# Transformer block: self-attention, cross-attention and gated feed-forward in fp32

A Trainium2 kernel in Tile, and a series of changes to it. Each change is traced through the code, then its result is given.

The kernel adds self-attention, cross-attention and a gated feed-forward to `x`; its sizes are S = 1024, D = 256, B = 2 and NPAIR = 8, so NT = 8, HP = 2, SH = 4, NU = 16 and SA = 128. In the self-attention loop over `p`, with n = p % 8 inside a unit, TensorE writes scores, VectorE takes maxima, ScalarE takes exponentials, DMAs exchange the statistics of the two key halves, GpSimd scales the members, VectorE transposes them, and `self_values` multiplies by V in the two sum banks at n = 3 and 4 and at n = 7 and 0. Projections for the next unit come from `work` in the two `mm` banks, and normalization steps come from `side`; past the first seven steps `run_work` is called at n = 1, 2, 5 and 6. The copies that empty these banks wait in `stores` and are issued by `flush(stores)`, as a rule in the next step, while output additions wait in `adds`, one of which is issued per step, apart from the first two of each `out_rounds`, which `then` issues. Tile orders the accesses that different engines make to each tile and hands a bank on only when every access of its earlier tile is done.

## The inputs

The reference program's inputs, by name, type and shape:

~~~text
x: float32 [2, 1024, 256]
ctx_768: float32 [2, 154, 192]
L0_xattn_ln1_g: float32 [256]
L0_xattn_ln1_b: float32 [256]
L0_xattn_ln2_g: float32 [256]
L0_xattn_ln2_b: float32 [256]
L0_xattn_ln3_g: float32 [256]
L0_xattn_ln3_b: float32 [256]
L0_xattn_sa_wq: float32 [256, 1024]
L0_xattn_sa_wk: float32 [256, 1024]
L0_xattn_sa_wv: float32 [256, 1024]
L0_xattn_sa_wo: float32 [1024, 256]
L0_xattn_sa_bo: float32 [256]
L0_xattn_ca_wq: float32 [256, 1024]
L0_xattn_ca_wk: float32 [192, 1024]
L0_xattn_ca_wv: float32 [192, 1024]
L0_xattn_ca_wo: float32 [1024, 256]
L0_xattn_ca_bo: float32 [256]
L0_xattn_ff_w1: float32 [256, 2048]
L0_xattn_ff_b1: float32 [2048]
L0_xattn_ff_w2: float32 [1024, 256]
L0_xattn_ff_b2: float32 [256]
~~~

## The kernel

This version passes the check below. Parts that the changes do not touch are left out, as marked.

~~~python
from contextlib import ExitStack
import concourse.bass as bass
import concourse.tile as tile
from concourse import mybir
from concourse.masks import make_identity
from concourse._compat import with_exitstack
F32 = mybir.dt.float32
AF = mybir.ActivationFunctionType
ALU = mybir.AluOpType
AX = mybir.AxisListType
P = 128
EPS = 1e-5
@with_exitstack
def tile_transformer_block(ctx: ExitStack, tc: tile.TileContext, a: dict, out: bass.AP):
    nc = tc.nc
    x, cond = a["x"], a["ctx_768"]
    w = {k[len("L0_xattn_"):]: v for k, v in a.items() if k.startswith("L0_xattn_")}
    B, S, D = x.shape
    T, DC = cond.shape[1:]
    DA = w["sa_wq"].shape[1]
    DF = w["ff_w2"].shape[0]
    DH = 64
    NPAIR = DA // (2 * DH)
    NQ = 4
    HP = NPAIR // NQ
    NT = S // P
    GT = 4
    NG = NT // GT
    NC = D // P
    HR = P // 2
    NH = D // HR
    CC = DC // 2
    KP = T // 2
    KB = 32
    NB = -(-T // KB)
    VC = 2 * P
    HB = 512
    QG = 2 * KB
    TP = NB * KB
    NM = P // QG
    QH = S // 2
    GH = QH // QG
    NK = HB // KB
    TG = HB // T
    NF = DF // P
    SH = GH // 2
    TF = 2
    LAG = SH // 2
    scale = DH ** -0.5
    const = ctx.enter_context(tc.tile_pool(name="const", bufs=1))
    one = ctx.enter_context(tc.tile_pool(name="one", bufs=1))
    wpool = ctx.enter_context(tc.tile_pool(name="w", bufs=1))
    p2 = ctx.enter_context(tc.tile_pool(name="p2", bufs=2))
    small = ctx.enter_context(tc.tile_pool(name="small", bufs=4))
    pt_ = ctx.enter_context(tc.tile_pool(name="pt", bufs=2))
    pp_ = ctx.enter_context(tc.tile_pool(name="pp", bufs=7))
    ps_m = ctx.enter_context(tc.tile_pool(name="ps_m", bufs=2, space=bass.MemoryType.PSUM))
    ps_o = ctx.enter_context(tc.tile_pool(name="ps_o", bufs=2, space=bass.MemoryType.PSUM))
    dram = ctx.enter_context(tc.tile_pool(name="dram", bufs=1, space=bass.MemoryType.DRAM))
    scored = ExitStack()
    ps_s = scored.enter_context(tc.tile_pool(name="ps_s", bufs=2, space=bass.MemoryType.PSUM))
    def mm_tile(name):
        return ps_m.tile([P, HB], F32, tag="mm", name=name)
    def sum_tile(name):
        return ps_o.tile([P, HB], F32, tag="po", name=name)
    xt = {
        (b, g): const.tile([P, GT, D], F32, tag=f"x{b}{g}", name=f"x{b}{g}")
        for b in range(B) for g in range(NG)
    }
    def load_x(queue, b, t):
        queue.dma_start(
            out=xt[b, t // GT][:, t % GT:t % GT + 2, :],
            in_=x[b, t * P:(t + 2) * P, :].rearrange("(t p) d -> p t d", p=P),
        )
# ... lines 75 to 78 left out
    cols = const.tile([P, n_rows], F32, tag="cols", name="cols")
# ... lines 80 to 86 left out
    rows = pp_.tile([n_rows - n_cols, P], F32, tag="P", name="rows")
# ... lines 88 to 97 left out
    def load_bias(n):
        bias[n] = one.tile([P, D], F32, tag="bias", name=n)
        nc.sync.dma_start(out=bias[n], in_=w[n].partition_broadcast(P))
    def load_rows(pool, tag, name, src, p, queue=nc.sync):
        c = src.shape[0] // p
        t = pool.tile([p, c, src.shape[1]], F32, tag=tag, name=name)
        queue.dma_start(out=t, in_=src.rearrange("(c p) f -> p c f", p=p))
        return t
    def load_slice(name, c0, n, p):
# ... lines 107 to 109 left out
        t = wpool.tile(
# ... lines 111 to 115 left out
    def load_weights(kind, pr, what):
        if kind == "sa" or what == "q":
            wsl[kind, pr, what] = load_slice(f"{kind}_w{what}", pr * P, P, HR)
        elif pr % 2 == 0:
            wsl[kind, pr, what] = load_slice(f"{kind}_w{what}", pr * P, VC, CC)
    def load_ahead_parts():
        def tile_of_x(t):
            nc.sync.dma_start(
                out=xt[B - 1, t // GT][:, t % GT, :], in_=x[B - 1, t * P:(t + 1) * P, :])
        tiles = [lambda t=t: tile_of_x(t) for t in tile_order("sa")]
        slots = [u * 2 * SH + n for u in range(1, 3) for n in (0, 1, 4, 5)]
        return dict(zip(slots, tiles))
    def load_out(kind, b, g):
        t = wo[kind, b, g] = p2.tile([P, HP, D], F32, tag="wo", name=f"{kind}_wo{b}_{g}")
        c0 = g * HP * P
        nc.sync.dma_start(
            out=t, in_=w[f"{kind}_wo"][c0:c0 + HP * P, :].rearrange("(i p) d -> p i d", p=P))
# ... lines 133 to 140 left out
    for b in range(B):
        cn.append(pp_.tile([KP, 2, DC], F32, tag="P", name=f"cn{b}"))
        nc.sync.dma_start(out=cn[b], in_=cond[b].rearrange("(t p) d -> p t d", p=KP))
    load_bias("sa_bo")
    power = const.tile([P, 2], F32, tag="power", name="power")
    nc.gpsimd.memset(power, -0.5)
    ident = const.tile([P, P], F32, tag="ident", name="ident")
    make_identity(nc, ident)
    ctxT = const.tile([CC, 2, B * TP], F32, tag="ctxT", name="ctxT")
    nc.gpsimd.memset(ctxT, 0.0)
    kT = const.tile([P, NPAIR, B * TP], F32, tag="kT", name="kT")
    def together(*pieces):
        dones = [piece() for piece in pieces]
        return lambda: [done() for done in dones]
    def turn_rows():
        pt = spare["bank"]("p_rows")
        nc.tensor.transpose(
            pt[:, :n_rows - n_cols], rows, ident[:n_rows - n_cols, :n_rows - n_cols]
        )
        return lambda: nc.scalar.copy(cols[:, n_cols:], pt[:, :n_rows - n_cols])
# ... lines 161 to 171 left out
    ends = const.tile([P, DA // 2], F32, tag="ends", name="ends")
# ... lines 173 to 175 left out
    def norm_pieces(kind, b, first=False):
# ... lines 177 to 181 left out
        def stats(t):
            if t == 0:
                st["hT"] = hT[kind, b] = p2.tile(
                    [P, nh, NC * S // nh], F32, tag="hT", name=f"hT_{ln}_{b}")
            if t % 2 == 0:
                st["mv", t] = small.tile([P, 2, 2], F32, tag="mv", name=f"mv_{ln}_{b}_{t}")
            s6 = small.tile([P, 6], F32, tag="st", name=f"st_{ln}_{b}_{t}")
            nc.vector.bn_stats(s6, xt[b, order[t] // GT][:, order[t] % GT, :])
            nc.vector.bn_aggr(st["mv", t // 2 * 2][:, t % 2, :], s6)
        def deviation(t):
            mv = st["mv", t]
            var = small.tile([P, 2], F32, tag="var", name=f"var_{ln}_{b}_{t}")
# ... lines 194 to 196 left out
            rstd = small.tile([P, 2], F32, tag="rstd", name=f"rstd_{ln}_{b}_{t}")
            nc.gpsimd.tensor_tensor(rstd, var, power, ALU.pow)
            st["rstd", t] = rstd
        def normalize(t):
            rstd = st["rstd", t]
            off = small.tile([P, 2], F32, tag="off", name=f"off_{ln}_{b}_{t}")
# ... lines 203 to 206 left out
            xn = pool.tile([P, nh, 2, D // nh], F32, tag=tag, name=f"xn_{ln}_{b}_{t}")
# ... lines 208 to 245 left out
    def tile_order(kind):
        if kind == "ff":
            return list(range(NT))
        return [t for i in range(NT // 2) for t in (i, NT // 2 + i)]
    def narrow(kind, b):
        return kind == "sa" or kind == "ca" and b < B - 1
    def add_biases(kind, b):
        bo = {"sa": "sa_bo", "ca": "ca_bo", "ff": "ff_b2"}[kind]
        def add(t):
            xs = xt[b, t // GT][:, t % GT, :]
            nc.gpsimd.tensor_tensor(xs, xs, bias[bo], ALU.add)
        later.extend(lambda t=t: add(t) for t in range(NT))
        if b == B - 1 and kind != "ff":
            later.append(lambda: load_bias({"sa": "ca_bo", "ca": "ff_b2"}[kind]))
    def norm_beside(kind, b):
        after = {"sa": None, "ca": "sa", "ff": "ca"}[kind]
        stats, deviation, normalize, turn = norm_pieces(kind, b)
        n = 1 if narrow(kind, b) else 2
        lag = {}
        for fns, first in ((turn, 3), (stats, 0), (deviation, 1), (normalize, 2)):
            for i, fn in enumerate(fns):
                t = i if fns is stats else 2 * i + 1
                lag.setdefault(first + t // n, []).append((fn, fns is turn))
        for k in range(NT // n + 3):
            tiles = tile_order(kind)[k * n:(k + 1) * n]
            needs = [(after, b, half, t) for half in range(NQ) for t in tiles if after]
            def step(fns):
                done = [fn() for fn, _ in fns]
                return next((fn for fn in done if fn), None)
            parts = [lag[k]]
            if kind == "ca" and b == B - 1 or kind == "ff" and b < B - 1:
                parts = [[f for f in lag[k] if f[1] == turns] for turns in (True, False)]
            for fns in parts:
                if fns:
                    side.append(
                        (any(turns for _, turns in fns), needs, lambda fns=fns: step(fns)))
        if not narrow(kind, b):
            side.append((False, (), lambda: add_biases(kind, b)))
    def two_banks(name):
        return [mm_tile(f"{name}_{r}") for r in range(2)]
    def project_both(pq, wt, h, m, t0=0, n=S // 2, at=0):
        for c in range(NH):
            for f in range(0, P, m):
                for r in range(2):
                    own = slice(r * HR, (r + 1) * HR)
                    nc.tensor.matmul(
                        pq[r][f:f + m, at:at + n], lhsT=wt[own, c, f:f + m],
                        rhs=h[own, c, t0:t0 + n], start=(c == 0), stop=(c == NH - 1),
                        tile_position=(r * HR, f),
                    )
    def take_both(dst, pq, mul=None, t0=0, n=S // 2, shared=False):
        for r in range(2):
            k0, own = r * S // 2 + t0, pq[r][:, :n]
            if mul is not None:
                if shared and r:
                    nc.vector.tensor_scalar(
                        dst[:, k0:k0 + n], own, mul, 1.0, op0=ALU.mult, op1=ALU.mult)
                else:
                    nc.scalar.activation(dst[:, k0:k0 + n], own, AF.Copy, scale=mul)
                continue
            dk = dst.rearrange("p (h n j) -> p n h j", h=2, j=KB)[:, k0 // QG:(k0 + n) // QG]
            own = own.rearrange("p (n h j) -> p n h j", h=2, j=KB)
            if shared and r:
                nc.vector.tensor_copy(dk, own)
            else:
                nc.scalar.copy(dk, own)
    def project_self_values(v, pv, wt, h, i0, n, soon):
        for i in range(i0, i0 + n):
            for c in range(NH):
                for r in range(2):
                    own = slice(r * HR, (r + 1) * HR)
                    nc.tensor.matmul(
                        pv[r][:, i * P:(i + 1) * P], lhsT=h[own, c, i * P:(i + 1) * P],
                        rhs=wt[own, c, :], start=(c == 0), stop=(c == NH - 1),
                        tile_position=(r * HR, 0),
                    )
        def store():
            tiles = [slice(r * GT + i0, r * GT + i0 + n) for r in range(2)]
            for r in range(2):
                nc.scalar.copy(
                    v[:, tiles[r], 0, :],
                    pv[r][:, i0 * P:(i0 + n) * P].rearrange("p (t d) -> p t d", d=P))
            if i0 + n == GT:
                move()
        def other_half():
            nc.sync.dma_start(out=v[:QG, :, 1, :], in_=v[QG:, :, 0, :])
            nc.sync.dma_start(out=v[QG:, :, 1, :], in_=v[:QG, :, 0, :])
        def move():
            if soon:
                other_half()
            else:
                later.append(other_half)
        return store
    def costing(n, fn):
        fn.banks = n
        return fn
    def self_unit(b, pr):
        qk["sa", b, pr] = (
            p2.tile([P, S], F32, tag="QT", name=f"q_sa{b}_{pr}"),
            p2.tile([P, S], F32, tag="KT", name=f"k_sa{b}_{pr}"),
            pt_.tile([P, NT, 2, P], F32, tag="V", name=f"v_sa{b}_{pr}"),
        )
    def self_queries(b, pr, m=KB, t0=0):
        pq = two_banks(f"pq_sa{b}_{pr}")
        project_both(pq, wsl["sa", pr, "q"], hT["sa", b], m, t0, S // 2 - t0)
        return lambda: take_both(qk["sa", b, pr][0], pq, scale, t0, S // 2 - t0)
    def self_pieces(b, pr):
        def q():
            self_unit(b, pr)
            return self_queries(b, pr)
        def k():
            pk = two_banks(f"pk_sa{b}_{pr}")
            project_both(pk, wsl["sa", pr, "k"], hT["sa", b], KB)
            return lambda: take_both(qk["sa", b, pr][1], pk)
        return [costing(2, q), costing(2, k)] + value_pieces(b, pr, 1)
    def value_pieces(b, pr, parts, soon=True):
        n = GT // parts
        return [
            costing(2, lambda i=i: project_self_values(
                qk["sa", b, pr][2], two_banks(f"pv_sa{b}_{pr}_{i}"), wsl["sa", pr, "v"],
                hT["sa", b], i * n, n, soon))
            for i in range(parts)
        ]
    def out_piece(kind, b, g, t):
        o = oT[kind, b, g]
        py = spare["out"](f"py_{kind}{b}_{g}_{t}")
        for e in range(2):
            for i in range(HP):
                nc.tensor.matmul(
                    py[:, e * D:(e + 1) * D], lhsT=o[:, i, (t + e) * P:(t + e + 1) * P],
                    rhs=wo[kind, b, g][:, i, :], start=(i == 0), stop=(i == HP - 1),
                )
        xs = xt[b, t // GT][:, t % GT:t % GT + 2, :].rearrange("p t d -> p (t d)")
        def add():
            nc.vector.tensor_tensor(xs, py, xs, ALU.add)
            added.update((kind, b, g, t + e) for e in range(2))
        add.adds = True
        return add
    def out_rounds(b, g, tiles):
        o = oT["sa", b, g]
        py = [bank(f"pr{b}_{g}_{t}") for bank, t in zip([sum_tile] * 2 + [mm_tile] * 2, tiles)]
        def cross(pair, swapped):
            for i in range(HP):
                for f in range(0, P, KB):
                    for r in (1, 0):
                        at = 2 * pair + (r ^ swapped)
                        own, t0 = slice(r * HR, (r + 1) * HR), tiles[at] * P + f
                        nc.tensor.matmul(
                            py[at][f:f + KB, :D], lhsT=o[own, i, t0:t0 + KB],
                            rhs=wo["sa", b, g][own, i, :],
                            start=swapped == 0 and i == 0, stop=swapped == 1 and i == HP - 1,
                            tile_position=(r * HR, f), skip_group_check=True)
        def second(pair):
            seen = small.tile([1, 1], F32, tag="seen", name=f"seen{b}_{g}_{tiles[2 * pair]}", bufs=1)
            nc.scalar.copy(seen, py[2 * pair][:1, :1])
            cross(pair, 1)
        def add(at):
            t = tiles[at]
            xs = xt[b, t // GT][:, t % GT, :]
            nc.vector.tensor_tensor(xs, py[at][:, :D], xs, ALU.add)
            added.add(("sa", b, g, t))
        for pair in range(2):
            cross(pair, 0)
        second(0)
        return [lambda: second(1)], [lambda at=at: add(at) for at in range(4)]
    def out_order(kind):
        return [t for t in tile_order("ff" if kind == "ca" else "ca") if t % 2 == 0]
    def scores(u, q, k, g):
        sc = ps_s.tile([P, 2, HB], F32, tag="s", name=f"s_{u}")
        for a4 in range(4):
            a2, h = divmod(a4, 2)
            for j in range(2):
                r = slice(j * DH, (j + 1) * DH)
                c = g * QG + a2 * KB
                nc.tensor.matmul(
                    sc[a4 * KB:(a4 + 1) * KB, j, :], lhsT=q[r, c:c + KB],
                    rhs=k[r, h * HB:(h + 1) * HB], start=True, stop=True,
                    tile_position=(j * DH, a4 * KB),
                )
        return sc
    def maxima(sc, st, i):
        nc.vector.tensor_reduce(st[:, 0, 0, i, :], sc, AX.X, ALU.max, negate=True)
    def exponents(u, sc, st, i, between=()):
        pr = pp_.tile([P, 2, HB], F32, tag="P", name=f"p_{u}")
        for j in range(2):
            for fn in between if j else ():
                fn()
            nc.scalar.activation(
                pr[:, j, :], sc[:, j, :], AF.Exp, bias=st[:, 0, 0, i, j:j + 1],
                accum_out=st[:, 0, 1, i, j:j + 1],
            )
        return pr
    def exchange(st, last=False):
        for a4 in range(4):
            o4 = a4 ^ 1
            (nc.scalar if last and a4 % 2 else nc.sync).dma_start(
                out=st[a4 * KB:(a4 + 1) * KB, 1], in_=st[o4 * KB:(o4 + 1) * KB, 0]
            )
    def differences(u, st):
        dd = small.tile([P, 2, 4], F32, tag="dd", name=f"dd_{u}")
        neg = st[:, :, 0].rearrange("p s i j -> p s (i j)")
        nc.gpsimd.tensor_tensor(dd, neg[:, ::-1, :], neg, ALU.subtract)
        nc.gpsimd.tensor_scalar(dd, dd, 0.0, 1.0, op0=ALU.min, op1=ALU.mult)
        return dd
    def denominators(u, st, dd):
        ee = small.tile([P, 2, 4], F32, tag="ee", name=f"ee_{u}")
        nc.scalar.activation(ee, dd, AF.Exp)
        zz = small.tile([P, 2, 4], F32, tag="zz", name=f"zz_{u}")
        nc.gpsimd.tensor_tensor(zz, ee, st[:, :, 1].rearrange("p s i j -> p s (i j)"), ALU.mult)
        den = small.tile([P, 4], F32, tag="den", name=f"den_{u}")
        nc.gpsimd.tensor_tensor(den, zz[:, 0, :], zz[:, 1, :], ALU.add)
        return ee, den
    def weigh(po, v, pT, t):
        for e in range(2):
            for a2 in range(2):
                r = slice(a2 * QG, (a2 + 1) * QG)
                n = 2 * t + (e ^ a2)
                for d in range(0, 2 * DH, KB):
                    nc.tensor.matmul(
                        po[a2][d:d + KB, :QH // 2],
                        lhsT=v[r, t, e, d:d + KB], rhs=pT[r, d // DH * NK + n, :],
                        start=(t == 0 and e == 0), stop=(t == NT - 1 and e == 1),
                        tile_position=(a2 * QG, d),
                    )
    work, outs = [], []
    side, lates = [], []
    stores, adds = [], []
    later, soon = [], []
    def run(piece):
        done = piece()
        if done is not None:
            (adds if getattr(done, "adds", False) else stores).append(done)
    def flush(queue):
        for fn in queue:
            fn()
        queue.clear()
    def run_work(n, n_side, bank=None, n_sum=0):
        while n > 0 and work:
            n -= work[0].banks
            run(work.pop(0))
        for _ in range(min(n_side, len(side))):
            needs_bank, needs, fn = side[0]
            if needs_bank and not bank and n <= 0 or not added.issuperset(needs):
                break
            if needs_bank and not bank:
                n -= 1
            spare["bank"] = bank or mm_tile
            run(fn)
            side.pop(0)
        for i in range(min(max(n, 0) + n_sum, len(outs))):
            spare["out"] = mm_tile if i < n else sum_tile
            run(outs.pop(0))
    def out_pieces(kind, b, half, tiles):
        outs.extend(lambda t=t: out_piece(kind, b, half, t) for t in tiles)
    units = [(b, pr) for b in range(B) for pr in range(NPAIR)]
    NU = len(units)
    SA = 2 * SH * NU
    slot, halves = {}, {}
    def reciprocals(p):
        v = slot[p]
        v["rd"] = small.tile([P, 4], F32, tag="rd", name=f"rd_{p}")
        nc.vector.reciprocal(v["rd"], v["den"])
    def weighted(p, i):
        v = slot[p]
        pr = v["members"][i]
        for j in range(2):
            c = 2 * i + j
            nc.gpsimd.tensor_scalar(
                pr[:, j, :], pr[:, j, :], v["rd"][:, c:c + 1], v["ee"][:, 0, c:c + 1],
                op0=ALU.mult, op1=ALU.mult,
            )
    def factors(p):
        v = slot[p]
        v["f"] = small.tile([P, 4], F32, tag="dd", name=f"f_{p}")
        nc.vector.tensor_tensor(v["f"], v["rd"], v["ee"][:, 0, :], ALU.mult)
    def weighted_beside(p, i):
        v = slot[p]
        pr = v["members"][i]
        for j in range(2):
            c = 2 * i + j
            nc.scalar.activation(pr[:, j, :], pr[:, j, :], AF.Copy, scale=v["f"][:, c:c + 1])
    def turn_group(p, i):
        if p < 0:
            return
        h, g = divmod(p, SH)
        if g == 0 and i == 0:
            halves[h] = pt_.tile([P, 2 * NK, QH // 2], F32, tag="pT", name=f"pT_{h}")
        c = (2 * g + i) * KB
        nc.vector.transpose(
            halves[h][:, :, c:c + KB],
            slot[p]["members"][i].rearrange("p j (n k) -> p (j n) k", k=KB)
        )
        if i == 1:
            del slot[p]
    def softmax_steps(p):
        before, older = slot.get(p - 1), slot.get(p - 2)
        if older:
            weighted(p - 2, 0)
        if before:
            before["dd"] = differences(p - 1, before["st"])
        if older:
            weighted(p - 2, 1)
    def softmax_join(p):
        if p in slot:
            v = slot[p]
            v["ee"], v["den"] = denominators(p, v["st"], v["dd"])
    def self_values(h, part):
        b, pr = units[h // 2]
        if part == 0:
            halves[h, "po"] = [sum_tile(f"po_{h}_{a2}") for a2 in range(2)]
            if pr % HP == 0 and h % 2 == 0:
                oT["sa", b, pr // HP] = pt_.tile([P, HP, S], F32, tag="oT", name=f"o_sa{b}_{pr}")
        po = halves[h, "po"]
        for t in range(NT // 2 * part, NT // 2 * (part + 1)):
            weigh(po, qk["sa", b, pr][2], halves[h], t)
        if part == 0:
            return None
        dst = oT["sa", b, pr // HP][:, pr % HP, (h % 2) * QH:(h % 2 + 1) * QH]
        def store():
            for a2 in range(2):
                nc.scalar.copy(
                    dst.rearrange("p (g a i) -> p g a i", a=2, i=KB)[:, :, a2, :],
                    po[a2][:, :QH // 2].rearrange("p (g i) -> p g i", i=KB),
                )
        return store
    def self_first(p):
        b, pr = units[p // (2 * SH)]
        g = p % (2 * SH)
        q, k, _ = qk["sa", b, pr]
        st = small.tile([P, 2, 2, 2, 2], F32, tag="st8", name=f"st_{p}")
        sc = [scores(f"{p}_{i}", q, k, 2 * g + i) for i in range(2)]
        maxima(sc[0], st, 0)
        if p >= 2:
            reciprocals(p - 2)
        maxima(sc[1], st, 1)
        def then(between, taken):
            members = [exponents(f"{p}_0", sc[0], st, 0, between)]
            softmax_steps(p)
            members.append(exponents(f"{p}_1", sc[1], st, 1))
            softmax_join(p - 1)
            exchange(st, p == SA - 1)
            slot[p] = {"st": st, "members": members}
            turn_group(p - 3, 1)
            for fn in taken:
                fn()
            if p >= 2:
                turn_group(p - 2, 0)
        return then
    held, kept, rounds = [], [], []
    def self_beside(ui):
        nxt = self_pieces(*units[ui + 1]) if ui + 1 < NU else cross_pieces(*units[0])
        if ui + 1 < NU:
            work.extend(nxt)
        else:
            work.extend(nxt[:1])
            held.extend(nxt[1:])
        if ui >= HP:
            ob, og = divmod((ui - HP) // HP, NQ)
            t0 = (ui % HP) * 2
            rounds.append((ob, og, [t + e for t in out_order("sa")[t0:t0 + 2] for e in range(2)]))
        if ui == 1:
            norm_beside("sa", 1)
        if ui in (4, 6):
            add_biases("sa", (ui - 4) // 2)
        if ui == NPAIR + 1:
            norm_beside("ca", 0)
    def load_ahead(p):
        ui, n = divmod(p, 2 * SH)
        for what in "qkv":
            at = {"q": 2, "k": 3, "v": 2 * SH - 1}[what] + 3 * (ui == 0 and what != "v")
            if n != at or ui + 2 >= NU and what == "k":
                continue
            if ui + 2 < NU:
                load_weights("sa", units[ui + 2][1], what)
            elif ui + 2 == NU or what == "q":
                load_weights("ca", units[ui + 2 - NU][1], what)
        if p == SA - SH:
            load_weights("ca", units[2][1], "q")
        if n == 2 * SH - 2 and ui % HP == 1 and p < SA - 2:
            k = ui // HP
            load_out("sa", *divmod(k, NQ))
        if p == 3:
            load_keys(3, 3)
        if p == SH + 1:
            load_ends()
        if p == SA - SH - 6:
            load_keys(6, 2)
    CG = [(t, min(TG, NT - t)) for t in range(0, NT, TG)]
    CA = len(CG) * NU
    crossed, pTc = {}, {}
    def cross_queries(b, pr, m=P, bank=mm_tile, tag="QT"):
        q = qk["ca", b, pr] = p2.tile([P, S], F32, tag=tag, name=f"q_ca{b}_{pr}")
        pq = [bank(f"pq_ca{b}_{pr}_{r}") for r in range(2)]
        project_both(pq, wsl["ca", pr, "q"], hT["ca", b], m)
        return lambda: take_both(q, pq, scale)
    def load_keys(pr, n):
        t = load_rows(wpool, "ck", f"ca_wk_{pr}", w["ca_wk"][:, pr * P:(pr + n) * P], CC)
        for i in range(n):
            wsl["ca", pr + i, "k"] = t[:, :, i * P:(i + 1) * P]
    def context_keys(pr, bank):
        pk = bank(f"pk_{pr}")
        for c in range(2):
            nc.tensor.matmul(
                pk[:, :B * TP], lhsT=wsl["ca", pr, "k"][:, c, :], rhs=ctxT[:, c, :],
                start=(c == 0), stop=(c == 1),
            )
        return lambda: nc.scalar.copy(kT[:, pr, :], pk[:, :B * TP])
    def load_ends():
        t = pt_.tile([CC, 2, 2, DA // 2], F32, tag="oT", name="ca_wv_ends")
        own = w["ca_wv"].rearrange("(c p) (h f) -> p c h f", p=CC, h=2)
        for c in range(2):
            nc.sync.dma_start(out=t[:, c], in_=own[:, c])
        wsl["ends"] = t
    vd = {
        (b, pr): dram.tile([TP, VC], F32, name=f"vd{b}_{pr}")
        for b in range(B) for pr in range(0, NPAIR, 2)
    }
    def context_ends():
        pe = mm_tile("pe")
        for c in range(2):
            for b in range(B):
# ... lines 667 to 673 left out
        def keep(b, pr):
            half, c0 = divmod(pr * P, DA // 2)
            last = (2 * b + half) * KB
            nc.sync.dma_start(out=vd[b, pr][P:, :], in_=ends[last:last + KB, c0:c0 + VC])
        def store():
            nc.scalar.copy(ends, pe)
            later.extend(
                lambda b=b, pr=pr: [keep(b, pr), keep(b, pr + 2)]
                for b in range(B) for pr in range(0, NPAIR, 4))
        return store
    def context_values(b, pr, bank=mm_tile):
        v = vs["ca", b, pr // 2] = pt_.tile([P, NB, VC], F32, tag="V", name=f"v_ca{b}_{pr}")
# ... lines 686 to 691 left out
        def store():
            own = one.tile([P, VC], F32, tag="own_v", name=f"own_v{b}_{pr}")
            nc.scalar.copy(own, pv[:, :VC])
            later.insert(0, lambda: nc.sync.dma_start(out=vd[b, pr][:P, :], in_=own))
            def back(a0):
                for a4 in range(a0, a0 + 2):
                    nc.sync.dma_start(
                        out=v[a4 * KB:(a4 + 1) * KB, :, :],
                        in_=vd[b, pr].rearrange("(n p) d -> p n d", p=KB))
# ... lines 701 to 703 left out
    def cross_pieces(b, pr):
        return [
            costing(2, lambda: cross_queries(b, pr, KB)),
            costing(2, lambda: cross_queries(*units[1], KB, tag="KT")),
        ]
    def cross_first(c):
# ... lines 710 to 713 left out
        sc = ps_s.tile([P, 2, HB], F32, tag="s", name=f"sc_{c}")
# ... lines 715 to 721 left out
        neg = small.tile([P, 2, 4], F32, tag="zz", name=f"neg_{c}")
# ... lines 723 to 726 left out
        def then(between=None):
            pr_ = pp_.tile([P, 2, TG, NB * KB], F32, tag="P", name=f"p_{c}")
            nc.gpsimd.memset(pr_[:, :, :, T:], 0.0)
            den = small.tile([P, 2, TG], F32, tag="den", name=f"den_{c}")
            for j in range(2):
                if j and between:
                    between()
                for i in range(nt):
                    nc.scalar.activation(
                        pr_[:, j, i, :T], sc[:, j, i * T:(i + 1) * T], AF.Exp,
                        bias=neg[:, j, i:i + 1], accum_out=den[:, j, i:i + 1],
                    )
            def late():
                rden = small.tile([P, 2, TG], F32, tag="rden", name=f"rden_{c}")
                nc.vector.reciprocal(rden[:, :, :nt], den[:, :, :nt])
                for j in range(2):
                    for i in range(nt):
                        nc.gpsimd.tensor_scalar(
                            pr_[:, j, i, :T], pr_[:, j, i, :T], rden[:, j, i:i + 1], 1.0,
                            op0=ALU.mult, op1=ALU.mult,
                        )
                crossed[c] = pr_
            return late
# ... lines 750 to 760 left out
    def cross_values(ui, banks):
        b, pr = units[ui]
        v, v0 = vs["ca", b, pr // 2], pr % 2 * P
        if pr % HP == 0:
            oT["ca", b, pr // HP] = pt_.tile([P, HP, S], F32, tag="oT", name=f"o_ca{b}_{pr}")
# ... lines 766 to 776 left out
        dst = oT["ca", b, pr // HP][:, pr % HP, :].rearrange(
            "p (t a q) -> p t a q", a=P // KB, q=KB)
        def store(copy, first):
            for a4 in range(first, P // KB, 2):
                copy(dst[:, :, a4, :], po[a4][:, :NT * KB].rearrange("p (t q) -> p t q", q=KB))
        return lambda: store(nc.vector.tensor_copy, 0), lambda: store(nc.scalar.copy, 1)
    def cross_beside(ui):
        if ui == 2:
            norm_beside("ca", B - 1)
        if ui > HP and ui % HP == 1:
            out_pieces("ca", *divmod(ui // HP - 1, NQ), out_order("ca"))
        if ui == NU - 5:
            norm_beside("ff", 0)
    def cross_drain(c):
        n = c - 2
        if 0 <= n < CA:
            cross_turn(n)
    NPR = B * 2
    BT = S // 4
    FU = NPR * NF
    wsum, wh, ub, psum, pools = {}, {}, {}, {}, {}
    def hold_gated():
        wf = pt_.tile([P, 2 * NK, QH // 2], F32, tag="pT", name="wf").rearrange("p a b -> p (a b)")
# ... lines 800 to 802 left out
        def part1(c, h, f):
            f0 = h * DF + f
            nc.sync.dma_start(out=w1[:, c, h, f:f + HB], in_=w["ff_w1"][c * P:(c + 1) * P, f0:f0 + HB])
        def part2(f):
            nc.sync.dma_start(
                out=w2[:, f:f + 2, :],
                in_=w["ff_w2"][f * P:(f + 2) * P, :].rearrange("(f p) d -> p f d", p=P),
            )
# ... lines 811 to 816 left out
    def part_tile(name):
        return pools["f"].tile([P, HB], F32, tag="f", name=name)
    def weight_sums(n):
        if n == 0:
            for i in (1, 2):
                wsum[i] = p2.tile([P, DF], F32, tag="KT", name=f"w1s{i}")
        if n == DF // (2 * P):
            wsum[4] = p2.tile([P, DF], F32, tag="QT", name="w1s4")
# ... lines 825 to 836 left out
    def token_sums(pair):
# ... lines 838 to 840 left out
        t = pp_.tile([P, 3, BT], F32, tag="P", name=f"hs{pair}")
# ... lines 842 to 859 left out
    def gate_first(n):
        pair, f = divmod(n, NF)
        if f == 0:
            one_u = pt_.tile([P, NF, BT], F32, tag="oT" if pair % 2 else "V", name=f"u{pair}_0")
# ... lines 864 to 866 left out
            else:
                other = pt_.tile([P, NF, BT], F32, tag="oT" if pair % 2 else "V", name=f"u{pair}_1")
            ub[pair] = (one_u, other)
        own = pp_.tile([P, 4, BT], F32, tag="P", name=f"own{n}")
# ... lines 871 to 880 left out
    def biases(n):
        c = row_of["ff_b1"] + n % NF
        return cols[:, c:c + 1], cols[:, c + NF:c + NF + 1]
# ... lines 884 to 912 left out
    def hold_sums():
        wx = pt_.tile([P, 2 * NK, QH // 2], F32, tag="pT", name="wx").rearrange("p a b -> p (a b)")
        n2 = NF // 2 * BT
        half["t"] = {
            i: wpool.tile([P, NF // 2, P], F32, tag=tag, name=f"w2s{i}", bufs=2 if tag == "wq" else 1)
# ... lines 918 to 926 left out
    def quarter(odd, d):
        return w2[:, odd::2, d * P:(d + 1) * P]
    def column_sums(n):
        t = half["t"]
        nc.vector.tensor_tensor(*[
            lambda: (t[5], quarter(0, 1), quarter(0, 0)),
            lambda: (t[6], quarter(1, 1), t[5]),
            lambda: (t[4], quarter(1, 0), t[6]),
            lambda: (t[7], quarter(1, 1), quarter(0, 1)),
        ][n](), ALU.subtract)
    def row_sums(pair, c):
        s = {i: own[:, c, :] for i, own in half["s"][pair % 2].items()}
        (a11, a12), (a21, a22) = ([ub[pair][j][:, 2 * c + e, :] for e in range(2)] for j in range(2))
        tt = nc.gpsimd.tensor_tensor
        tt(s[5], a21, a22, ALU.add)
        tt(s[6], s[5], a11, ALU.subtract)
        tt(s[3], a12, s[6], ALU.subtract)
        tt(a21, a11, a21, ALU.subtract)
# ... lines 945 to 966 left out
        def plus(x, y):
            nc.vector.tensor_tensor(x, y, x, ALU.add)
        def send(j, queue):
            t = 2 * TF * pair % NT + j * TF + i
            queue.dma_start(out=out[b, t * P:(t + 1) * P, :], in_=xt[b, g][:, j * TF + i, :])
# ... lines 972 to 984 left out
    def sum_slot():
        return partial(*sums.pop(0))
    with tc.manual_schedule():
        stats, deviation, normalize, turn = norm_pieces("sa", 0, True)
        spare["bank"] = sum_tile
        def emit(*pieces):
            for piece in pieces:
                run(piece)
            flush(stores)
        self_unit(*units[0])
        own = [ps_s.tile([P, 2, HB], F32, tag="s", name=f"first_{r}") for r in range(2)]
        banks = {"q": [own[r][:, 0, :] for r in range(2)], "k": [own[r][:, 1, :] for r in range(2)]}
        def part(what, i):
            at = banks[what] if i < 2 else banks["k2"]
            project_both(at, wsl["sa", 0, what], hT["sa", 0], P, i * P, P, i % 2 * P)
        def take(what, i):
            at = banks[what] if i < 2 else banks["k2"]
            take_both(qk["sa", 0, 0]["qk".index(what)], at, scale if what == "q" else None,
                      i * P, 2 * P, shared=True)
        for _ in range(27):
            nc.tensor.transpose(own[0][:, 1, :P], ident, ident)
        emit(stats[0], stats[1], deviation[0])
        emit(stats[2], stats[3], normalize[0], deviation[1], stats[4], normalize[1])
# ... lines 1008 to 1019 left out
        copies = turn[3]()
        banks["k2"] = two_banks("first_k")
        part("k", 2)
        copies()
# ... lines 1024 to 1030 left out
        ahead[1] = lambda: load_weights("sa", units[1][1], "q")
        side.append((True, (), lambda: together(*(lambda b=b: turn_context(b) for b in range(B)))))
        side.append((True, (), lambda: context_keys(0, sum_tile)))
        side.append((True, (), lambda: together(*(
            lambda pr=pr: context_keys(pr, sum_tile) for pr in (1, 2)))))
        side.append((True, (), turn_rows))
        work.append(costing(2, lambda: self_queries(*units[0], P, 2 * P)))
        work.extend(value_pieces(*units[0], 2, False))
        for p in range(SA):
            if p % (2 * SH) == 0:
                self_beside(p // (2 * SH))
            if p == SA - SH:
                work.extend(held)
                held.clear()
            ui, n = divmod(p, 2 * SH)
            then = self_first(p)
            flush(stores)
            between, taken = (), ()
            if rounds and n == (2 if ui == NU - 1 else 2 * SH - 2):
                between, taken = out_rounds(*rounds.pop(0))
            then(between, taken[:2])
            if adds:
                adds.pop(0)()
            adds.extend(taken[2:])
            flush(kept)
            if later and (p < 4 or n in (2, 4, 6) and p < SA - 2):
                later.pop(0)()
            if p in ahead:
                ahead[p]()
            load_ahead(p)
            if p < 2 * SH - 1 or p % SH in (1, 2):
                run_work(2 if p < SA - SH else 1, n > SH or p < SH, sum_tile)
                if n == SH + 1:
                    stores.reverse()
                if p == LAG:
                    load_weights("sa", units[1][1], "v")
                if p == 3 * SH + 2:
                    run(context_ends)
                elif p == SH + 2:
                    run(lambda: together(*(
                        lambda pr=pr: context_keys(pr, sum_tile) for pr in (3, 4))))
                    flush(stores)
                elif p == SA - 2:
                    run(lambda: context_values(*units[0]))
                    for pr in (6, 7):
                        run(lambda: context_keys(pr, sum_tile))
                    flush(stores)
            else:
                if p == SH + 3:
                    kept.append(context_keys(5, mm_tile))
                run(lambda: self_values(p // SH - 1 - (p % SH == 0), int(p % SH == 0)))
        for c in range(CA):
            if c == 0:
                pTc["ring"] = pt_.tile(
                    [P, 2 * NK, QH // 2], F32, tag="pT", name="pT_ca"
                ).rearrange("p a b -> p (a b)")[:, :3 * 2 * NB * NT * KB].rearrange(
                    "p (u n j q) -> p u n j q", u=3, n=NB, j=2)
            if c == SH:
                out_pieces("sa", B - 1, NQ - 1, out_order("sa"))
                w1, w2, parts = hold_gated()
                add_biases("ca", 0)
                others = later[:] + [lambda: None] * (len(parts) - len(later))
                later[:] = [fn for pair in zip(parts, others) for fn in pair] + others[len(parts):]
            ui, n = divmod(c, len(CG))
            nxt = units[ui + 1] if ui + 1 < NU else None
            if n == 0:
                cross_beside(ui)
            elif n == 1 and 1 <= ui < NU - 2:
                load_weights("ca", units[ui + 2][1], "q")
            elif n == 2 and nxt and ui:
                load_weights("ca", nxt[1], "v")
            flush(adds)
            between = None
            if c < 2:
                if c == 0:
                    turn_group(SA - 3, 1)
                reciprocals(SA + c - 2)
                factors(SA + c - 2)
            then = cross_first(c)
            if c < 2:
                weighted(SA + c - 2, 0)
                weighted_beside(SA + c - 2, 1)
                if c == 0:
                    slot[SA - 1]["dd"] = differences(SA - 1, slot[SA - 1]["st"])
                    between = lambda: softmax_join(SA - 1)
            flush(stores)
            flush(lates)
            if n == 0 and ui > 1:
                own, between = cross_values(ui - 2, [mm_tile] * 2 + [sum_tile] * 2)
                lates.append(then(between))
                own()
            else:
                lates.append(then(between))
            if c < 2:
                turn_group(SA + c - 2, 0)
                turn_group(SA + c - 2, 1)
            cross_drain(c)
            if c == 0:
                run(lambda: self_values(2 * NU - 2, 1))
            elif c == 1:
                run(lambda: cross_queries(*units[2]))
            elif c in (2, 3):
                run(lambda: self_values(2 * NU - 1, c - 2))
            elif n == 0:
                run_work(0, 1)
# ... lines 1136 to 1168 left out
        pools["f"] = ctx.enter_context(
            tc.tile_pool(name="ps_f", bufs=4, space=bass.MemoryType.PSUM))
# ... lines 1171 to 1214 left out
_INS = [
# ... lines 1216 to 1222 left out
def kernel(**inputs):
# ... lines 1224 to 1228 left out
    for name in _INS:
        v = _np.ascontiguousarray(inputs[name])
        arrays[f"in_{name}_dram"] = v
        args[name] = nc.dram_tensor(
# ... lines 1233 to 1235 left out
    out = nc.dram_tensor("out_0_dram", shape, F32, kind="ExternalOutput").ap()
# ... lines 1237 to 1241 left out
~~~

## The check

Each version is built for the chip and then run in the instruction-level simulator with its race detector on. The run must end, and the outputs must be finite and agree with the reference within bounds. A version can fail by a data race (a PSUM bank conflict among them), a semaphore race, a deadlock, NaN or inf, wrong values, a read of memory that it has not written, or a refusal by the build. The simulator fills memory that was never written with NaN and refuses most reads of bytes that still belong to an earlier tile. Tile gives a tile its slot at its first write; tiles of one tag take their slots in the order in which the code first writes them, while other ready work may be reordered; a deadlock over slots is found when the kernel is built.

## Change 1, to the kernel above

~~~diff
--- before.py
+++ after.py
@@ -381,33 +381,6 @@
             added.update((kind, b, g, t + e) for e in range(2))
         add.adds = True
         return add
-    def out_rounds(b, g, tiles):
-        o = oT["sa", b, g]
-        py = [bank(f"pr{b}_{g}_{t}") for bank, t in zip([sum_tile] * 2 + [mm_tile] * 2, tiles)]
-        def cross(pair, swapped):
-            for i in range(HP):
-                for f in range(0, P, KB):
-                    for r in (1, 0):
-                        at = 2 * pair + (r ^ swapped)
-                        own, t0 = slice(r * HR, (r + 1) * HR), tiles[at] * P + f
-                        nc.tensor.matmul(
-                            py[at][f:f + KB, :D], lhsT=o[own, i, t0:t0 + KB],
-                            rhs=wo["sa", b, g][own, i, :],
-                            start=swapped == 0 and i == 0, stop=swapped == 1 and i == HP - 1,
-                            tile_position=(r * HR, f), skip_group_check=True)
-        def second(pair):
-            seen = small.tile([1, 1], F32, tag="seen", name=f"seen{b}_{g}_{tiles[2 * pair]}", bufs=1)
-            nc.scalar.copy(seen, py[2 * pair][:1, :1])
-            cross(pair, 1)
-        def add(at):
-            t = tiles[at]
-            xs = xt[b, t // GT][:, t % GT, :]
-            nc.vector.tensor_tensor(xs, py[at][:, :D], xs, ALU.add)
-            added.add(("sa", b, g, t))
-        for pair in range(2):
-            cross(pair, 0)
-        second(0)
-        return [lambda: second(1)], [lambda at=at: add(at) for at in range(4)]
     def out_order(kind):
         return [t for t in tile_order("ff" if kind == "ca" else "ca") if t % 2 == 0]
     def scores(u, q, k, g):
@@ -425,11 +398,9 @@
         return sc
     def maxima(sc, st, i):
         nc.vector.tensor_reduce(st[:, 0, 0, i, :], sc, AX.X, ALU.max, negate=True)
-    def exponents(u, sc, st, i, between=()):
+    def exponents(u, sc, st, i):
         pr = pp_.tile([P, 2, HB], F32, tag="P", name=f"p_{u}")
         for j in range(2):
-            for fn in between if j else ():
-                fn()
             nc.scalar.activation(
                 pr[:, j, :], sc[:, j, :], AF.Exp, bias=st[:, 0, 0, i, j:j + 1],
                 accum_out=st[:, 0, 1, i, j:j + 1],
@@ -578,20 +549,18 @@
         if p >= 2:
             reciprocals(p - 2)
         maxima(sc[1], st, 1)
-        def then(between, taken):
-            members = [exponents(f"{p}_0", sc[0], st, 0, between)]
+        def then():
+            members = [exponents(f"{p}_0", sc[0], st, 0)]
             softmax_steps(p)
             members.append(exponents(f"{p}_1", sc[1], st, 1))
             softmax_join(p - 1)
             exchange(st, p == SA - 1)
             slot[p] = {"st": st, "members": members}
             turn_group(p - 3, 1)
-            for fn in taken:
-                fn()
             if p >= 2:
                 turn_group(p - 2, 0)
         return then
-    held, kept, rounds = [], [], []
+    held, kept = [], []
     def self_beside(ui):
         nxt = self_pieces(*units[ui + 1]) if ui + 1 < NU else cross_pieces(*units[0])
         if ui + 1 < NU:
@@ -602,7 +571,7 @@
         if ui >= HP:
             ob, og = divmod((ui - HP) // HP, NQ)
             t0 = (ui % HP) * 2
-            rounds.append((ob, og, [t + e for t in out_order("sa")[t0:t0 + 2] for e in range(2)]))
+            out_pieces("sa", ob, og, out_order("sa")[t0:t0 + 2])
         if ui == 1:
             norm_beside("sa", 1)
         if ui in (4, 6):
@@ -1042,24 +1011,20 @@
             if p == SA - SH:
                 work.extend(held)
                 held.clear()
-            ui, n = divmod(p, 2 * SH)
             then = self_first(p)
             flush(stores)
-            between, taken = (), ()
-            if rounds and n == (2 if ui == NU - 1 else 2 * SH - 2):
-                between, taken = out_rounds(*rounds.pop(0))
-            then(between, taken[:2])
+            then()
             if adds:
                 adds.pop(0)()
-            adds.extend(taken[2:])
             flush(kept)
+            ui, n = divmod(p, 2 * SH)
             if later and (p < 4 or n in (2, 4, 6) and p < SA - 2):
                 later.pop(0)()
             if p in ahead:
                 ahead[p]()
             load_ahead(p)
             if p < 2 * SH - 1 or p % SH in (1, 2):
-                run_work(2 if p < SA - SH else 1, n > SH or p < SH, sum_tile)
+                run_work(2 if p < SA - SH else 1, n in (2, SH + 1) or p < SH, sum_tile)
                 if n == SH + 1:
                     stores.reverse()
                 if p == LAG:
~~~

The change removes `out_rounds`, sends the self-attention output projection through `out_pieces` and `run_work`, and runs side steps at `n in (2, SH + 1)`. Two things are to be checked: whether every `mm` bank taken by `out_piece` is read by its `add` before a later tile needs it, and whether the side steps complete each `hT` before its projections read it.

From `ui` 2 on, `out_pieces("sa", ob, og, out_order("sa")[t0:t0 + 2])` queues two pieces per unit. The calls of `run_work` at n = 1, 2 and 5 spend both banks on the q, k and v pieces, so at n = 6 `work` is empty and both pieces take `mm` tiles. The v banks were emptied by `flush(stores)` earlier in that step. `adds.pop(0)()` issues one `add` at n = 7 and one at n = 0; the next q takes its banks at n = 1. In the last unit the pieces run at n = 2, their adds at n = 3 and 4, and the held queries at n = 5. Every bank is read in time.

Side steps run at n = 2 and n = 5, two per unit, and a narrow norm has 11. Those for `sa` run from p = 10 to p = 50; the q piece of unit 8 reads `hT["sa", 1]` at p = 57. Those for `ca` run from p = 74 to p = 114, with their tiles already in `added`; `cross_queries` reads at p = 121. A step's sum bank is emptied at n = 3 or 6, before `self_values` takes both at n = 3 or 7.

Verdict: it passes the check.

Result: the version passed the check.

## Change 2, on top of change 1

~~~diff
--- before.py
+++ after.py
@@ -381,6 +381,25 @@
             added.update((kind, b, g, t + e) for e in range(2))
         add.adds = True
         return add
+    def out_rounds(b, g, tiles):
+        o = oT["sa", b, g]
+        py = [bank(f"pr{b}_{g}_{t}") for bank, t in zip([sum_tile] * 2 + [mm_tile] * 2, tiles)]
+        for n, places in enumerate(((0, 1), (2, 3), (1, 0), (3, 2))):
+            for i in range(HP):
+                for f in range(0, P, KB):
+                    for r, at in enumerate(places):
+                        own, t0 = slice(r * HR, (r + 1) * HR), tiles[at] * P + f
+                        nc.tensor.matmul(
+                            py[at][f:f + KB, :D], lhsT=o[own, i, t0:t0 + KB],
+                            rhs=wo["sa", b, g][own, i, :], start=(n < 2 and i == 0),
+                            stop=(n > 1 and i == HP - 1), tile_position=(r * HR, f),
+                            skip_group_check=True)
+        def add(at):
+            t = tiles[at]
+            xs = xt[b, t // GT][:, t % GT, :]
+            nc.vector.tensor_tensor(xs, py[at][:, :D], xs, ALU.add)
+            added.add(("sa", b, g, t))
+        return [lambda at=at: add(at) for at in range(4)]
     def out_order(kind):
         return [t for t in tile_order("ff" if kind == "ca" else "ca") if t % 2 == 0]
     def scores(u, q, k, g):
@@ -549,7 +568,7 @@
         if p >= 2:
             reciprocals(p - 2)
         maxima(sc[1], st, 1)
-        def then():
+        def then(between):
             members = [exponents(f"{p}_0", sc[0], st, 0)]
             softmax_steps(p)
             members.append(exponents(f"{p}_1", sc[1], st, 1))
@@ -557,10 +576,11 @@
             exchange(st, p == SA - 1)
             slot[p] = {"st": st, "members": members}
             turn_group(p - 3, 1)
+            flush(between)
             if p >= 2:
                 turn_group(p - 2, 0)
         return then
-    held, kept = [], []
+    held, kept, rounds = [], [], []
     def self_beside(ui):
         nxt = self_pieces(*units[ui + 1]) if ui + 1 < NU else cross_pieces(*units[0])
         if ui + 1 < NU:
@@ -571,7 +591,7 @@
         if ui >= HP:
             ob, og = divmod((ui - HP) // HP, NQ)
             t0 = (ui % HP) * 2
-            out_pieces("sa", ob, og, out_order("sa")[t0:t0 + 2])
+            rounds.append((ob, og, [t + e for t in out_order("sa")[t0:t0 + 2] for e in range(2)]))
         if ui == 1:
             norm_beside("sa", 1)
         if ui in (4, 6):
@@ -1011,20 +1031,24 @@
             if p == SA - SH:
                 work.extend(held)
                 held.clear()
+            ui, n = divmod(p, 2 * SH)
             then = self_first(p)
             flush(stores)
-            then()
+            taken = []
+            if rounds and n == (2 if ui == NU - 1 else 2 * SH - 2):
+                taken = out_rounds(*rounds.pop(0))
+            then(taken[:2])
             if adds:
                 adds.pop(0)()
+            adds.extend(taken[2:])
             flush(kept)
-            ui, n = divmod(p, 2 * SH)
             if later and (p < 4 or n in (2, 4, 6) and p < SA - 2):
                 later.pop(0)()
             if p in ahead:
                 ahead[p]()
             load_ahead(p)
             if p < 2 * SH - 1 or p % SH in (1, 2):
-                run_work(2 if p < SA - SH else 1, n in (2, SH + 1) or p < SH, sum_tile)
+                run_work(2 if p < SA - SH else 1, n > SH or p < SH, sum_tile)
                 if n == SH + 1:
                     stores.reverse()
                 if p == LAG:
~~~

The change moves the self-attention output projection from `out_pieces` to a four-round `out_rounds` issued between `self_first` and `then`, and sets the side condition to `n > SH`. Two things are to be checked: whether matmuls of the two row groups never write one bank of `py` at the same time, and whether all four banks of `py` are free when `out_rounds` takes them.

Round 0 has `places` (0, 1), so row group r = 1, on partitions 64 to 127, accumulates into `py[1]`. Round 1 writes `py[2]` and `py[3]`. Round 2 has (1, 0), and its first matmul, r = 0 with i = 0 and f = 0, writes partitions 0 to 31 of `py[1]`. The last r = 1 matmul on that quadrant is i = 1, f = 0 of round 0, with 22 matmuls between. All of them are TensorE work on one queue, and the first reader of `py[1]` is its `add`, issued later, so nothing between waits for the earlier write to finish.

The Trainium skill's page on PSUM says that different row tiles cannot access one bank at the same time and leaves their ordering to software. Its TensorE page has matmuls of different row tiles run concurrently, so program order is not that ordering.

At n = 6 `flush(stores)` precedes `out_rounds` and empties the v banks and any side bank of n = 5; the `po` banks were emptied at n = 5. All four banks are free, but the two row groups race on `py[1]`.

Verdict: it fails with a data race.

Result: the version failed with a data race.

~~~text
PsumBankConflict: PSUM bank conflict (core 0): PE WRITE(pr0_0_1_2437) and the earlier PE WRITE(pr0_0_1_2437) both use PSUM bank 3, partitions 0-31, and nothing orders them: the earlier instruction is PE instruction #1338 and engine PE is only synchronized with PE instructions through #1312. PSUM collision: two Tensor Engine matmuls from different row tiles (stationary operands at SBUF partitions 64 and 0, tiling mode 64x32) write the same PSUM bank quadrant (partitions 0-31 and 0-31) without ordering. The PE array runs different row tiles of one tiling mode concurrently; on trn2 this is NRT error 1004 (PSUM_COLLISION) at 4 or more fp32 columns per matmul and silently wrong sums at 1-2 columns. Order the two with a semaphore wait, or put them on different banks. (neuron-cc's scheduler fences such pairs, in a pass concourse does not run; Tile serializes the accesses to each PSUM bank.)
[cut]
~~~

## Change 3, to the kernel above

~~~diff
--- before.py
+++ after.py
@@ -354,7 +354,7 @@
             self_unit(b, pr)
             return self_queries(b, pr)
         def k():
-            pk = two_banks(f"pk_sa{b}_{pr}")
+            pk = [sum_tile(f"pk_sa{b}_{pr}_{r}") for r in range(2)]
             project_both(pk, wsl["sa", pr, "k"], hT["sa", b], KB)
             return lambda: take_both(qk["sa", b, pr][1], pk)
         return [costing(2, q), costing(2, k)] + value_pieces(b, pr, 1)
@@ -406,8 +406,8 @@
             added.add(("sa", b, g, t))
         for pair in range(2):
             cross(pair, 0)
-        second(0)
-        return [lambda: second(1)], [lambda at=at: add(at) for at in range(4)]
+        return [lambda pair=pair: second(pair) for pair in range(2)], [
+            lambda at=at: add(at) for at in range(4)]
     def out_order(kind):
         return [t for t in tile_order("ff" if kind == "ca" else "ca") if t % 2 == 0]
     def scores(u, q, k, g):
@@ -505,10 +505,10 @@
         v = slot[p]
         v["rd"] = small.tile([P, 4], F32, tag="rd", name=f"rd_{p}")
         nc.vector.reciprocal(v["rd"], v["den"])
-    def weighted(p, i):
+    def weighted(p, i, js=(0, 1)):
         v = slot[p]
         pr = v["members"][i]
-        for j in range(2):
+        for j in js:
             c = 2 * i + j
             nc.gpsimd.tensor_scalar(
                 pr[:, j, :], pr[:, j, :], v["rd"][:, c:c + 1], v["ee"][:, 0, c:c + 1],
@@ -541,10 +541,9 @@
         before, older = slot.get(p - 1), slot.get(p - 2)
         if older:
             weighted(p - 2, 0)
+            weighted(p - 2, 1, (0,))
         if before:
             before["dd"] = differences(p - 1, before["st"])
-        if older:
-            weighted(p - 2, 1)
     def softmax_join(p):
         if p in slot:
             v = slot[p]
@@ -579,7 +578,9 @@
             reciprocals(p - 2)
         maxima(sc[1], st, 1)
         def then(between, taken):
-            members = [exponents(f"{p}_0", sc[0], st, 0, between)]
+            members = [exponents(f"{p}_0", sc[0], st, 0, between[:1])]
+            for fn in between[1:]:
+                fn()
             softmax_steps(p)
             members.append(exponents(f"{p}_1", sc[1], st, 1))
             softmax_join(p - 1)
@@ -603,12 +604,8 @@
             ob, og = divmod((ui - HP) // HP, NQ)
             t0 = (ui % HP) * 2
             rounds.append((ob, og, [t + e for t in out_order("sa")[t0:t0 + 2] for e in range(2)]))
-        if ui == 1:
-            norm_beside("sa", 1)
         if ui in (4, 6):
             add_biases("sa", (ui - 4) // 2)
-        if ui == NPAIR + 1:
-            norm_beside("ca", 0)
     def load_ahead(p):
         ui, n = divmod(p, 2 * SH)
         for what in "qkv":
@@ -1039,6 +1036,8 @@
         for p in range(SA):
             if p % (2 * SH) == 0:
                 self_beside(p // (2 * SH))
+            if p in (3 * SH, 2 * SH * (NPAIR + 1) + SH):
+                norm_beside("sa" if p == 3 * SH else "ca", int(p == 3 * SH))
             if p == SA - SH:
                 work.extend(held)
                 held.clear()
@@ -1059,7 +1058,7 @@
                 ahead[p]()
             load_ahead(p)
             if p < 2 * SH - 1 or p % SH in (1, 2):
-                run_work(2 if p < SA - SH else 1, n > SH or p < SH, sum_tile)
+                run_work(2 if p < SA - SH else 1, n == SH + 1 or p < SH, sum_tile)
                 if n == SH + 1:
                     stores.reverse()
                 if p == LAG:
@@ -1079,6 +1078,8 @@
                 if p == SH + 3:
                     kept.append(context_keys(5, mm_tile))
                 run(lambda: self_values(p // SH - 1 - (p % SH == 0), int(p % SH == 0)))
+                if n == SH - 1:
+                    run_work(0, 1)
         for c in range(CA):
             if c == 0:
                 pTc["ring"] = pt_.tile(
~~~

The change puts `pk` in sum banks, moves `second(0)` into the returned list, gives `weighted` a `js` argument, and reschedules `norm_beside` and the side steps. Two things are to be checked: whether both `pk` banks are emptied before `self_values` takes sum banks, and whether each half of both members is scaled exactly once before `turn_group` reads it.

The k piece is the second of three, so from unit 1 on it runs at n = 2. The `po` pair taken at n = 7 is copied out by the store flushed at n = 1. `take_both` for `pk` enters `stores` and is flushed at n = 3, before `self_values` with part 0 takes both sum banks in that step. In unit 0 the k piece runs at p = 4, is flushed at p = 5, and the first `self_values` comes at p = 7. Two tiles meet two free banks, so this place holds.

`softmax_steps(p)` now calls `weighted(p - 2, 0)`, whose default `js` covers both halves of member 0, and `weighted(p - 2, 1, (0,))`, which covers only j = 0 of member 1. The cross loop's `weighted` and `weighted_beside` serve slots 126 and 127 alone.

For slots 0 to 125 the j = 1 half of member 1 is scaled zero times. It still holds bare exponentials when `turn_group(p - 3, 1)` transposes it: column 3 of `rd` and of `ee` was never applied. `weigh` then sums unnormalized weights for the second head of each pair in the odd groups of 64 queries of these slots, and the output is wrong.

Verdict: it gives wrong values.

Result: the version gave wrong values.

~~~text
output 0 (2, 1024, 256): relative error 3.833e+00 (under 2e-2 is asked for); farthest at (0, 961, 70): 35.84563446044922 for 1.579643726348877
~~~

## Change 4, to the kernel above

~~~diff
--- before.py
+++ after.py
@@ -603,12 +603,8 @@
             ob, og = divmod((ui - HP) // HP, NQ)
             t0 = (ui % HP) * 2
             rounds.append((ob, og, [t + e for t in out_order("sa")[t0:t0 + 2] for e in range(2)]))
-        if ui == 1:
-            norm_beside("sa", 1)
         if ui in (4, 6):
             add_biases("sa", (ui - 4) // 2)
-        if ui == NPAIR + 1:
-            norm_beside("ca", 0)
     def load_ahead(p):
         ui, n = divmod(p, 2 * SH)
         for what in "qkv":
@@ -1039,6 +1035,8 @@
         for p in range(SA):
             if p % (2 * SH) == 0:
                 self_beside(p // (2 * SH))
+            if p in (3 * SH, 2 * SH * (NPAIR + 1) + SH):
+                norm_beside("sa" if p == 3 * SH else "ca", int(p == 3 * SH))
             if p == SA - SH:
                 work.extend(held)
                 held.clear()
@@ -1060,8 +1058,6 @@
             load_ahead(p)
             if p < 2 * SH - 1 or p % SH in (1, 2):
                 run_work(2 if p < SA - SH else 1, n > SH or p < SH, sum_tile)
-                if n == SH + 1:
-                    stores.reverse()
                 if p == LAG:
                     load_weights("sa", units[1][1], "v")
                 if p == 3 * SH + 2:
~~~

The change queues `norm_beside` for `sa` and `ca` half a unit later, from the loop over `p`, and drops `stores.reverse()`. Two things are to be checked: whether the `norm_beside` steps fill each `hT` before its projections read it, and whether running `stores` in queue order empties every PSUM bank before its next tile is written.

Both new calls of `norm_beside` stand at n = 4, at p = 12 and p = 76. Side steps need n > SH, which among the calls of `run_work` means n = 5 and 6, so the first steps can run at p = 13 and p = 77, after the queueing. A narrow norm has NT + 3 = 11 steps, two per unit. Those for `sa` end at p = 53, and the q piece of unit 8 reads `hT["sa", 1]` at p = 57. Those for `ca` end at p = 117, and `cross_queries` reads at p = 121. Their `needs` hold: tile 0 joins `added` at p = 70, and tile 2, wanted at p = 93, at p = 78.

After n = 5 `stores` holds the v piece's `store` and whatever the side step returned. `flush` issues every entry in one pass at n = 6, ahead of `out_rounds`, which then takes two sum and two `mm` tiles. The entries read different tiles, whose matmuls were issued at n = 5. Neither depends on the other or on a later matmul, so queue order empties the same banks in the same step.

Verdict: it passes the check.

Result: the version passed the check.

## Change 5, to the kernel above

~~~diff
--- before.py
+++ after.py
@@ -425,11 +425,9 @@
         return sc
     def maxima(sc, st, i):
         nc.vector.tensor_reduce(st[:, 0, 0, i, :], sc, AX.X, ALU.max, negate=True)
-    def exponents(u, sc, st, i, between=()):
+    def exponents(u, sc, st, i):
         pr = pp_.tile([P, 2, HB], F32, tag="P", name=f"p_{u}")
         for j in range(2):
-            for fn in between if j else ():
-                fn()
             nc.scalar.activation(
                 pr[:, j, :], sc[:, j, :], AF.Exp, bias=st[:, 0, 0, i, j:j + 1],
                 accum_out=st[:, 0, 1, i, j:j + 1],
@@ -578,20 +576,18 @@
         if p >= 2:
             reciprocals(p - 2)
         maxima(sc[1], st, 1)
-        def then(between, taken):
-            members = [exponents(f"{p}_0", sc[0], st, 0, between)]
+        def then():
+            members = [exponents(f"{p}_0", sc[0], st, 0)]
             softmax_steps(p)
             members.append(exponents(f"{p}_1", sc[1], st, 1))
             softmax_join(p - 1)
             exchange(st, p == SA - 1)
             slot[p] = {"st": st, "members": members}
             turn_group(p - 3, 1)
-            for fn in taken:
-                fn()
             if p >= 2:
                 turn_group(p - 2, 0)
         return then
-    held, kept, rounds = [], [], []
+    held, kept = [], []
     def self_beside(ui):
         nxt = self_pieces(*units[ui + 1]) if ui + 1 < NU else cross_pieces(*units[0])
         if ui + 1 < NU:
@@ -602,7 +598,7 @@
         if ui >= HP:
             ob, og = divmod((ui - HP) // HP, NQ)
             t0 = (ui % HP) * 2
-            rounds.append((ob, og, [t + e for t in out_order("sa")[t0:t0 + 2] for e in range(2)]))
+            out_pieces("sa", ob, og, out_order("sa")[t0:t0 + 2])
         if ui == 1:
             norm_beside("sa", 1)
         if ui in (4, 6):
@@ -1042,17 +1038,13 @@
             if p == SA - SH:
                 work.extend(held)
                 held.clear()
-            ui, n = divmod(p, 2 * SH)
             then = self_first(p)
             flush(stores)
-            between, taken = (), ()
-            if rounds and n == (2 if ui == NU - 1 else 2 * SH - 2):
-                between, taken = out_rounds(*rounds.pop(0))
-            then(between, taken[:2])
+            then()
             if adds:
                 adds.pop(0)()
-            adds.extend(taken[2:])
             flush(kept)
+            ui, n = divmod(p, 2 * SH)
             if later and (p < 4 or n in (2, 4, 6) and p < SA - 2):
                 later.pop(0)()
             if p in ahead:
@@ -1060,8 +1052,6 @@
             load_ahead(p)
             if p < 2 * SH - 1 or p % SH in (1, 2):
                 run_work(2 if p < SA - SH else 1, n > SH or p < SH, sum_tile)
-                if n == SH + 1:
-                    stores.reverse()
                 if p == LAG:
                     load_weights("sa", units[1][1], "v")
                 if p == 3 * SH + 2:
~~~

The change routes the self-attention output projection through `out_pieces`, takes the `between` and `taken` hooks out of `exponents` and `then`, and drops `stores.reverse()`. Two things are to be checked: whether each bank that `out_piece` takes is read by its `add` before a later tile needs it, and whether `stores` in queue order empties its banks in time.

In `out_piece` each matmul contracts all 128 partitions, and the two groups of `py` use separate halves of one bank, one finishing before the next starts. The q, k and v pieces use up the calls of `run_work` at n = 1, 2 and 5, so the unit's two pieces run at n = 6, both with i < n = 2 and hence in `mm` tiles. Their adds are popped at n = 7 and n = 0, and the next q takes two `mm` tiles at n = 1. In the last unit the pieces run at n = 2, the adds at n = 3 and 4, and the held queries at n = 5. Each bank is read before it is wanted.

At n = 5 `stores` receives the v piece's `store` and then any copy of the side step. `flush(stores)` at n = 6 issues both before `run_work` hands `mm` tiles to the output pieces. From unit 1 on, a side step that needs a bank runs at n = 5 and takes it from `sum_tile`, and its copy is flushed at n = 6, before `self_values` takes both sum banks at n = 7. The entries read different tiles, so their order inside one flush holds nothing back.

Verdict: it passes the check.

Result: the version passed the check.

## Change 6, on top of change 4

~~~diff
--- before.py
+++ after.py
@@ -354,7 +354,7 @@
             self_unit(b, pr)
             return self_queries(b, pr)
         def k():
-            pk = two_banks(f"pk_sa{b}_{pr}")
+            pk = [sum_tile(f"pk_sa{b}_{pr}_{r}") for r in range(2)]
             project_both(pk, wsl["sa", pr, "k"], hT["sa", b], KB)
             return lambda: take_both(qk["sa", b, pr][1], pk)
         return [costing(2, q), costing(2, k)] + value_pieces(b, pr, 1)
@@ -406,8 +406,8 @@
             added.add(("sa", b, g, t))
         for pair in range(2):
             cross(pair, 0)
-        second(0)
-        return [lambda: second(1)], [lambda at=at: add(at) for at in range(4)]
+        return [lambda pair=pair: second(pair) for pair in range(2)], [
+            lambda at=at: add(at) for at in range(4)]
     def out_order(kind):
         return [t for t in tile_order("ff" if kind == "ca" else "ca") if t % 2 == 0]
     def scores(u, q, k, g):
@@ -505,10 +505,10 @@
         v = slot[p]
         v["rd"] = small.tile([P, 4], F32, tag="rd", name=f"rd_{p}")
         nc.vector.reciprocal(v["rd"], v["den"])
-    def weighted(p, i):
+    def weighted(p, i, js=(0, 1)):
         v = slot[p]
         pr = v["members"][i]
-        for j in range(2):
+        for j in js:
             c = 2 * i + j
             nc.gpsimd.tensor_scalar(
                 pr[:, j, :], pr[:, j, :], v["rd"][:, c:c + 1], v["ee"][:, 0, c:c + 1],
@@ -583,6 +583,8 @@
             softmax_steps(p)
             members.append(exponents(f"{p}_1", sc[1], st, 1))
             softmax_join(p - 1)
+            if p >= 2:
+                weighted(p - 2, 1, (1,))
             exchange(st, p == SA - 1)
             slot[p] = {"st": st, "members": members}
             turn_group(p - 3, 1)
@@ -1057,7 +1059,9 @@
                 ahead[p]()
             load_ahead(p)
             if p < 2 * SH - 1 or p % SH in (1, 2):
-                run_work(2 if p < SA - SH else 1, n > SH or p < SH, sum_tile)
+                run_work(2 if p < SA - SH else 1, n == SH + 1 or p < SH, sum_tile)
+                if n == SH + 1:
+                    stores.reverse()
                 if p == LAG:
                     load_weights("sa", units[1][1], "v")
                 if p == 3 * SH + 2:
@@ -1075,6 +1079,8 @@
                 if p == SH + 3:
                     kept.append(context_keys(5, mm_tile))
                 run(lambda: self_values(p // SH - 1 - (p % SH == 0), int(p % SH == 0)))
+                if n == SH - 1:
+                    run_work(0, 1)
         for c in range(CA):
             if c == 0:
                 pTc["ring"] = pt_.tile(
~~~

The change puts `pk` in sum banks, returns both `second` calls from `out_rounds`, adds a `weighted` call after `softmax_join`, restores `stores.reverse()`, and moves side steps to `SH - 1` and `SH + 1`. Two things are to be checked: whether each half of both members is scaled exactly once before `turn_group`, and whether both `pk` banks are emptied before `self_values` needs them.

`softmax_steps(p)` is as in the version it starts from: it calls `weighted(p - 2, 0)` and `weighted(p - 2, 1)`, and the default `js=(0, 1)` makes each cover both halves. After `softmax_join(p - 1)` the added line `weighted(p - 2, 1, (1,))` multiplies `pr[:, 1, :]` of member 1 in place once more, by column 3 of `rd` and of `ee`. The slot is still there, since `turn_group(p - 3, 1)` deletes only slot p - 3, and member 1 of slot p - 2 is transposed at step p + 1.

The counts per half are 1 and 1 for member 0, but 1 and 2 for member 1, for slots 0 to 125. The second head of each pair, in the odd groups of 64 queries of these slots, is weighed with its softmax factor squared.

From unit 1 on the k piece takes both sum banks at n = 2, after the `po` store is flushed at n = 1. Its `take_both` is flushed at n = 3, ahead of `self_values`; in unit 0 it runs at p = 4 and is flushed at p = 5, before the first `self_values` at p = 7, so `pk` is safe. The squared factor alone makes the output wrong.

Verdict: it gives wrong values.

Result: the version gave wrong values.

~~~text
output 0 (2, 1024, 256): relative error 6.770e-02 (under 2e-2 is asked for); farthest at (0, 709, 189): -0.2146143913269043 for -0.8927755355834961
~~~
